# A change to a kernel

A Trainium2 kernel in raw Bass. Each change is traced through the code before it is run; then its result is given, and at the end why.

## The inputs

From the reference program:

~~~python
kernel_name = 'mk_xattn_ffn_d1_seqx_r8_4ef74f'
~~~

The reference program's inputs, by name, type and shape:

~~~text
x: float32 [32, 128, 128]
ctx_1024: float32 [32, 128, 128]
mask_BxS2_bf1: bool [32, 128]
L0_xattn_Wq: float32 [128, 128]
L0_xattn_Wkv: float32 [256, 128]
L0_xattn_Wc: float32 [128, 128]
L0_ffn_router_w: float32 [8, 128]
L0_ffn_w1: float32 [8, 512, 128]
L0_ffn_b1: float32 [8, 512]
L0_ffn_w2: float32 [8, 128, 512]
L0_ffn_b2: float32 [8, 128]
~~~

## The kernel

This version passes the check below. Parts that the changes do not touch are left out, as marked.

~~~python
from contextlib import ExitStack
import concourse.bass as bass
from concourse import mybir
F32 = mybir.dt.float32
BF16 = mybir.dt.bfloat16
U8 = mybir.dt.uint8
ALU = mybir.AluOpType
ACT = mybir.ActivationFunctionType
AX = mybir.AxisListType
P = 128
BATCH, SEQ, D = 32, 128, 128
HEADS = 16
HD = D // HEADS
PAIRS = HEADS // 2
GB = 4
GROUPS = BATCH // GB
GT = GB * SEQ
GH = GB * HEADS
EPS = 1e-5
EXPERTS, FF = 8, 512
FC = FF // P
HALF = P // 2
SLOT = 2 * HD
SIDE_ROW = 6 * SLOT
SHIFT_ROW = SIDE_ROW + 3
ROWS = SIDE_ROW + 6
Q_PARTS = (0, 0, 1, 1, 0, 2)
K_PARTS = (0, 1, 0, 1, 2, 0)
UNITS = HEADS // 4
# ... lines 30 to 36 stand in the diff
    for _ in range(3):
        bits = np.array(rest, np.float32).view(np.uint32)
        top = np.array((int(bits) & 0xFFFF0000), np.uint32).view(np.float32)
        parts.append(float(top))
        rest = np.float32(rest - top)
    return parts
def xattn_ffn(nc, x, ctx_t, mask, mask_t, wq_t, wkv_t, wc_t, router_t, w1_t, b1_t, w2_t, b2, out):
    stack = ExitStack()
    with stack:
        def sb(name, shape, dt=F32):
            return stack.enter_context(nc.sbuf_tensor(name, shape, dt))
        def ps(name, shape, dt=F32):
            return stack.enter_context(nc.psum_tensor(name, shape, dt))
        def sem(name):
            return stack.enter_context(nc.semaphore(name))
# ... lines 52 to 59 stand in the diff
        wkv_sb = sb("wkv_sb", [P, 2 * D])
# ... lines 61 to 68 stand in the diff
        var_eps = sb("var_eps", [P, GB])
        minus_half = sb("minus_half", [P, GB])
        zero = sb("zero", [P, 1])
        rstd = sb("rstd", [P, GB])
        qscale = sb("qscale", [P, GB])
        xq = sb("xq", [P, GB, D])
        xq_t = sb("xq_t", [P, GT])
        q32 = sb("q32", [P, GT])
        k32 = sb("k32", [P, GT])
        qpart = [sb(f"qpart{i}", [P, GT], BF16) for i in range(3)]
# ... lines 79 to 93 stand in the diff
        w1_sb = sb("w1_sb", [P, EXPERTS, FF])
        w2_sb = sb("w2_sb", [P, EXPERTS, FC, D])
        b1_sb = sb("b1_sb", [P, EXPERTS, FC])
        b2_sb = sb("b2_sb", [EXPERTS, D])
        iota_i = sb("iota_i", [P, EXPERTS], mybir.dt.int32)
        iota8 = sb("iota8", [P, EXPERTS])
        logits = sb("logits", [P, GB, EXPERTS])
        chosen = [sb(f"chosen{i}", [P, GB, EXPERTS]) for i in range(2)]
        tmp8 = sb("tmp8", [P, GB, EXPERTS])
        masked = sb("masked", [P, GB, EXPERTS])
        top = [sb(f"top{i}", [P, GB]) for i in range(2)]
        index = sb("index", [P, GB])
        gap = sb("gap", [P, GB])
        ratio = sb("ratio", [P, GB])
# ... lines 108 to 120 stand in the diff
        x_loaded = sem("x_loaded")
# ... lines 122 to 133 stand in the diff
        ln_moments = sem("ln_moments")
        ln_var = sem("ln_var")
        ln_rstd = sem("ln_rstd")
        ln_scale = sem("ln_scale")
        xq_ready = sem("xq_ready")
        xqt_done = sem("xqt_done")
        xqt_copied = sem("xqt_copied")
        q_done = sem("q_done")
        q_copied = sem("q_copied")
        k_done = sem("k_done")
        k_masked = sem("k_masked")
        v_done = sem("v_done")
        v_copied = sem("v_copied")
        q_split = sem("q_split")
        k_split = sem("k_split")
        smax_done = sem("smax_done")
        max_taken = sem("max_taken")
        shift_split = sem("shift_split")
        shift_turned = sem("shift_turned")
        shift_copied = sem("shift_copied")
# ... lines 154 to 159 stand in the diff
        yt_copied = sem("yt_copied")
        proj_done = sem("proj_done")
        resid_done = sem("resid_done")
        out_stored = sem("out_stored")
        router_steps = sem("router_steps")
        ratio_done = sem("ratio_done")
        logits_done = sem("logits_done")
        gate_done = sem("gate_done")
        gate_copied = sem("gate_copied")
        bias_done = sem("bias_done")
        hidden_done = sem("hidden_done")
        gelu_done = sem("gelu_done")
        expert_done = sem("expert_done")
        expert_added = sem("expert_added")
        ffn_loaded = sem("ffn_loaded")
# ... lines 175 to 181 stand in the diff
        @block.sync
        def _(sp):
            sp.dma_start(mask_rows8[:], mask).then_inc(masks_loaded, 16)
            sp.dma_start(mask_cols8[:], mask_t).then_inc(masks_loaded, 16)
            sp.dma_start(xs[:, 0:GB, :], x[:, 0:GB, :]).then_inc(x_loaded, 16)
            sp.dma_start(xs[:, GB:, :], x[:, GB:, :]).then_inc(x_loaded, 16)
            sp.dma_start(wq_sb[:], wq_t).then_inc(weights_loaded, 16)
            sp.dma_start(wkv_sb[:], wkv_t).then_inc(weights_loaded, 16)
            sp.dma_start(wc_sb[:], wc_t).then_inc(weights_loaded, 16)
# ... lines 191 to 246 stand in the diff
        @block.gpsimd
        def _(pool):
            nc.gpsimd.memset(ident[:], 0.0).then_inc(ident_zero, 1)
            nc.gpsimd.memset(ident_b[:], 0.0).then_inc(ident_zero, 1)
            pool.wait_ge(ident_zero, 2)
            for m in (ident, ident_b):
                nc.gpsimd.affine_select(out=m[:], in_=m[:], compare_op=ALU.not_equal, fill=1.0, base=0,
                                        pattern=[[-1, P]], channel_multiplier=1).then_inc(ident_made, 1)
            nc.gpsimd.iota(iota_i[:], [[1, EXPERTS]], base=EXPERTS, channel_multiplier=0).then_inc(ident_made, 1)
# ... lines 256 to 262 stand in the diff
                pool.wait_ge(src_ready, g + 1)
                nc.gpsimd.tensor_tensor(parts[0][:], src[:], no_shift, ALU.add).then_inc(step, 1)
                pool.wait_ge(step, 4 * g + 1)
                nc.gpsimd.tensor_tensor(rest[:], src[:], parts[0][:], ALU.subtract).then_inc(step, 1)
                pool.wait_ge(step, 4 * g + 2)
# ... lines 268 to 285 stand in the diff
        @block.scalar
        def _(act):
            def copy_xqt(g, first=False):
                act.wait_ge(xqt_done, g + 1)
                if not first:
                    act.wait_ge(q_done, g)
                nc.scalar.activation(xq_t[:], prep[:], ACT.Copy).then_inc(xqt_copied, 1)
            def copy_q(g, first=False):
                act.wait_ge(q_done, g + 1)
                if not first:
                    act.wait_ge(q_split, 4 * g)
                nc.scalar.activation(q32[:], prep[:], ACT.Copy).then_inc(q_copied, 1)
# ... lines 298 to 313 stand in the diff
                    act.wait_ge(attn_done, n - 1 + CREDIT)
                w = HEADS * SEQ // 2
                nc.scalar.activation(probs[np_][:, u * w:(u + 1) * w],
                                     sexp[u][:].rearrange("p i h q -> p (i h q)"), ACT.Exp).then_inc(exp_done, 1)
            def copy_yt(n, first):
                act.wait_ge(yt_done, n + 1 + CREDIT)
# ... lines 320 to 355 stand in the diff
                copy_xqt(g + GROUPS, True)
                act.wait_ge(router_steps, ROUTER_STEPS * g + 10)
                nc.scalar.activation(ratio[:], gap[:], ACT.Exp).then_inc(ratio_done, 1)
                act.wait_ge(gate_done, g + 1)
                nc.scalar.activation(gate_t[:], prep[0:EXPERTS, :], ACT.Copy).then_inc(gate_copied, 1)
                for e in range(EXPERTS):
                    for c in range(FC):
                        m = FC * e + c
                        act.wait_ge(hidden_done, EXPERTS * FC * g + m + 1)
                        if e >= 2:
                            act.wait_ge(expert_done, EXPERTS * g + e - 1)
                        nc.scalar.activation(hidden[e % 2][:, c, :], hidden_ps[m % 4], ACT.Gelu,
                                             bias=b1_sb[:, e, c:c + 1]).then_inc(gelu_done, 1)
        @block.tensor
        def _(pe):
            def turn_xq(g):
                pe.wait_ge(xq_ready, GB * (g + 1))
                for b in range(GB):
                    last = nc.tensor.transpose(prep[:, b * SEQ:(b + 1) * SEQ], xq[:, b, :], ident[:])
                last.then_inc(xqt_done, 1)
            def project_q(g):
# ... lines 377 to 396 stand in the diff
                    for hp in range(2):
                        last = nc.tensor.matmul(smax[j % 2][:, i, hp, :], qstack[gp][0:ROWS, 2 * u + i, hp, ks],
                                                kstack[gp][0:ROWS, 2 * u + i, ks], start=True, stop=True)
                last.then_inc(smax_done, 1)
            def scores_for_exp(n, b, gp, u, free):
                if free:
                    pe.wait_ge(exp_done, 2 * n + u - 1)
                ks = slice(b * SEQ, (b + 1) * SEQ)
                for i in range(4):
                    last = nc.tensor.matmul(sexp[u][:, i, :, :], kstack[gp][0:ROWS, 4 * u + i, ks],
                                            qstack[gp][0:ROWS, 4 * u + i, :, ks], start=True, stop=True)
                last.then_inc(sexp_done, 1)
            def attend(n, b, gp, first):
                pe.wait_ge(exp_done, 2 * n + 2)
# ... lines 411 to 426 stand in the diff
            for g in range(2):
                if g:
                    pe.wait_ge(q_copied, g)
                project_k(g, g)
                pe.wait_ge(k_masked, g + 1)
                turn_xq(g)
                project_q(g)
# ... lines 434 to 489 stand in the diff
            with pe.Fori(0, GROUPS) as g:
                turn_xq(g + GROUPS)
                pe.wait_ge(xqt_copied, g + GROUPS + 1)
                for b in range(GB):
                    last = nc.tensor.matmul(tail[:, b * EXPERTS:(b + 1) * EXPERTS], xq_t[:, b * SEQ:(b + 1) * SEQ],
                                            router_sb[:], start=True, stop=True)
                last.then_inc(logits_done, 1)
                def up(e):
                    for c in range(FC):
                        m = FC * e + c
                        if m >= 4:
                            pe.wait_ge(gelu_done, EXPERTS * FC * g + m - 3)
                        nc.tensor.matmul(hidden_ps[m % 4], w1_sb[:, e, c * P:(c + 1) * P], xq_t[:],
                                         start=True, stop=True).then_inc(hidden_done, 1)
                def down(e):
                    pe.wait_ge(gelu_done, EXPERTS * FC * g + FC * (e + 1))
                    if e >= 2:
                        pe.wait_ge(expert_added, (EXPERTS + 1) * GB * g + GB * e)
                    for b in range(GB):
                        for c in range(FC):
                            last = nc.tensor.matmul(expert_ps[e % 2][:, b, :], hidden[e % 2][:, c, b * SEQ:(b + 1) * SEQ],
                                                    w2_sb[:, e, c, :], start=(c == 0), stop=(c == FC - 1))
                    last.then_inc(expert_done, 1)
                up(0)
                pe.wait_ge(router_steps, ROUTER_STEPS * (g + 1) + 1)
                for b in range(GB):
                    last = nc.tensor.transpose(prep[0:EXPERTS, b * SEQ:(b + 1) * SEQ], gate[:, b, :], ident[:])
                last.then_inc(gate_done, 1)
                pe.wait_ge(gate_copied, g + 1)
                for b in range(GB):
                    last = nc.tensor.matmul(tail[:, b * D:(b + 1) * D], gate_t[:, b * SEQ:(b + 1) * SEQ], b2_sb[:],
                                            start=True, stop=True)
                last.then_inc(bias_done, 1)
# ... lines 523 to 525 left out
                    down(e)
        @block.vector
        def _(dve):
            steps = [0]
            def step(ins):
                steps[0] += 1
                ins.then_inc(mask_prep, 1)
            dve.sem_inc(resid_done, CREDIT)
            dve.wait_ge(masks_loaded, 32)
            step(nc.vector.tensor_copy(mask_rows[:], mask_rows8[:]))
            step(nc.vector.tensor_scalar(mask_cols[:], mask_cols8[:], float(HD) ** -0.5, None, ALU.mult))
            step(nc.vector.memset(key_terms[:, 3:6, :], 1.0))
# ... lines 538 to 543 stand in the diff
                step(nc.vector.tensor_copy(query_terms[:, s, :], mask_rows[:]))
            def layernorm_stats(g, done=0):
                for b in range(GB):
                    nc.vector.bn_stats(stats[:, b, :], xs[:, GB * g + b, :]).then_inc(ln_stats, 1)
                dve.wait_ge(ln_stats, GB * (g + done + 1))
                mean_sum, mean_diff, moment_sum, diff_sq = (ln_tmp[:, i, :] for i in range(4))
                nc.vector.tensor_tensor(mean_sum, stats[:, :, 1], stats[:, :, 4], ALU.add).then_inc(ln_moments, 1)
                nc.vector.tensor_tensor(mean_diff, stats[:, :, 1], stats[:, :, 4], ALU.subtract).then_inc(ln_moments, 1)
                nc.vector.tensor_tensor(moment_sum, stats[:, :, 2], stats[:, :, 5], ALU.add).then_inc(ln_moments, 1)
                dve.wait_ge(ln_moments, 6 * (g + done) + 3)
                nc.vector.tensor_scalar(mean[:], mean_sum, 0.5, None, ALU.mult).then_inc(ln_moments, 1)
                nc.vector.scalar_tensor_tensor(out=diff_sq, in0=mean_diff, scalar=0.25, in1=mean_diff,
# ... lines 556 to 559 left out
            def layernorm_apply(g, first=False, done=0):
                dve.wait_ge(ln_rstd, g + done + 1)
                if done:
                    nc.vector.tensor_copy(qscale[:], rstd[:]).then_inc(ln_scale, 1)
                else:
                    nc.vector.tensor_tensor(qscale[:], rstd[:], mask_cols[:, bass.ds(GB * g, GB)], ALU.mult).then_inc(ln_scale, 1)
                dve.wait_ge(ln_scale, g + done + 1)
                if not first:
                    dve.wait_ge(xqt_done, g + done)
                for b in range(GB):
                    nc.vector.tensor_scalar(xq[:, b, :], xs[:, GB * g + b, :], mean[:, b:b + 1], qscale[:, b:b + 1],
# ... lines 571 to 604 stand in the diff
                dve.wait_ge(proj_done, n + 1 + CREDIT)
                nc.vector.tensor_tensor(xs[:, n, :], xs[:, n, :], tail[:, 0:D], ALU.add).then_inc(resid_done, 1)
            dve.wait_ge(x_loaded, 32)
            for g in range(2):
# ... lines 609 to 636 stand in the diff
            nc.vector.tensor_copy(iota8[:], iota_i[:]).then_inc(router_steps, 1)
            with dve.Fori(0, GROUPS) as g:
                dve.wait_ge(resid_done, BATCH + CREDIT)
                layernorm_stats(g, GROUPS)
                layernorm_apply(g, False, GROUPS)
                count = [0]
                def did(ins, wait=True):
                    count[0] += 1
                    ins.then_inc(router_steps, 1)
                    if wait:
                        dve.wait_ge(router_steps, ROUTER_STEPS * g + count[0] + 1)
# ... lines 648 to 651 left out
                did(nc.vector.tensor_copy(logits[:], tail[:, 0:GB * EXPERTS].rearrange("p (b e) -> p b e", b=GB)))
                for k, src in enumerate((logits, masked)):
                    did(nc.vector.tensor_reduce(top[k][:], src[:], AX.X, ALU.max))
                    if k:
                        did(nc.vector.tensor_tensor(gap[:], top[1][:], top[0][:], ALU.subtract))
                    did(nc.vector.tensor_tensor(tmp8[:], src[:], wide(top[k]), ALU.is_equal))
# ... lines 658 to 667 left out
                did(nc.vector.reciprocal(share[0][:], index[:]))
# ... lines 669 to 674 left out
                for b in range(GB):
                    nc.vector.tensor_tensor(xs[:, GB * g + b, :], xs[:, GB * g + b, :], tail[:, b * D:(b + 1) * D],
# ... lines 677 to 684 left out
def kernel(x, ctx_1024, mask_BxS2_bf1, L0_xattn_Wq, L0_xattn_Wkv, L0_xattn_Wc, L0_ffn_router_w, L0_ffn_w1, L0_ffn_b1,
# ... lines 686 to 692 left out
    def pair_columns(w_t):
        return w_t.reshape(D, PAIRS, 2, HD).transpose(0, 2, 3, 1).reshape(D, D)
    x, ctx = np.asarray(x), np.asarray(ctx_1024)
    mask = np.asarray(mask_BxS2_bf1).view(np.uint8)
    wkv_t = np.asarray(L0_xattn_Wkv).T
    arrays = {
        "x": lay(x.transpose(1, 0, 2)),
        "ctx_t": lay(ctx.transpose(2, 0, 1).reshape(D, BATCH * SEQ)),
        "mask": lay(mask.reshape(GROUPS, GT)),
# ... lines 702 to 707 left out
        "b1_t": lay(np.asarray(L0_ffn_b1).reshape(EXPERTS, FC, P).transpose(2, 0, 1)),
        "w2_t": lay(np.asarray(L0_ffn_w2).reshape(EXPERTS, D, FC, P).transpose(3, 0, 2, 1)),
# ... lines 710 to 714 left out
    out = nc.dram_tensor("out_dram", (SEQ, BATCH, D), mb.dt.float32, kind="ExternalOutput").ap()
# ... lines 716 to 718 left out
~~~

## The check

Each version is built for the chip and then run in the instruction-level simulator with its race detector on. The run must end, and the outputs must be finite and agree with the reference within bounds. A version can fail by a data race, a semaphore race, a deadlock, NaN or inf, wrong values, a read of memory that it has not written, or a refusal by the build. The simulator fills memory that was never written with NaN and refuses most reads of bytes that still belong to an earlier tile.

## Change 1, to the kernel above

~~~diff
--- before.py
+++ after.py
@@ -30,7 +30,10 @@
 UW = 4 * SEQ
 ROUTER_STEPS = 19
 CREDIT = 1
-S1_SPREAD = (6, 5, 5, 0)
+RING = 3
+LOOPED = 6
+SHIFT_COLS = 6
+HEADROOM = 32
 def bf16_parts(value):
     import numpy as np
     rest, parts = np.float32(value), []
@@ -52,8 +55,6 @@
         xs = sb("xs", [P, BATCH, D])
         mask_rows8 = sb("mask_rows8", [GROUPS, GT], U8)
         mask_rows = sb("mask_rows", [GROUPS, GT], BF16)
-        key_terms = sb("key_terms", [GROUPS, 6, GT], BF16)
-        query_terms = sb("query_terms", [GROUPS, 6, GT], BF16)
         mask_cols8 = sb("mask_cols8", [P, BATCH], U8)
         mask_cols = sb("mask_cols", [P, BATCH])
         wq_sb = sb("wq_sb", [P, D])
@@ -61,8 +62,8 @@
         wc_sb = sb("wc_sb", [P, D])
         ident = sb("ident", [P, P])
         ident_b = sb("ident_b", [P, P], BF16)
-        ctx_sb = [sb(f"ctx{i}", [P, GT]) for i in range(2)]
-        kmask = [sb(f"kmask{i}", [P, GT], BF16) for i in range(2)]
+        ctx_sb = [sb(f"ctx{i}", [P, GT]) for i in range(RING)]
+        kmask = [sb(f"kmask{i}", [P, GT], BF16) for i in range(RING)]
         stats = sb("stats", [P, GB, 6])
         mean = sb("mean", [P, GB])
         ln_tmp = sb("ln_tmp", [P, 4, GB])
@@ -79,15 +80,17 @@
         kpart = [sb(f"kpart{i}", [P, GT], BF16) for i in range(3)]
         qrest = sb("qrest", [P, GT])
         krest = sb("krest", [P, GT])
-        qstack = [sb(f"qstack{i}", [P, PAIRS, 2, GT], BF16) for i in range(2)]
-        kstack = [sb(f"kstack{i}", [P, PAIRS, GT], BF16) for i in range(2)]
-        negmax = sb("negmax", [P, PAIRS, 2, GB])
-        shift = sb("shift", [P, 3, GH], BF16)
-        shift_rest = sb("shift_rest", [P, GH])
-        shift_t = sb("shift_t", [P, 2, SEQ], BF16)
+        qstack = [sb(f"qstack{i}", [P, PAIRS, 2, GT], BF16) for i in range(RING)]
+        kstack = [sb(f"kstack{i}", [P, PAIRS, GT], BF16) for i in range(RING)]
+        negmax = sb("negmax", [P, PAIRS, 2])
+        shift = [sb(f"shift{i}", [P, SHIFT_COLS, HEADS], BF16) for i in range(2)]
+        shift_rest = sb("shift_rest", [P, HEADS])
+        shift_t = [sb(f"shift_t{i}", [3 * HEADS, SEQ], BF16) for i in range(2)]
         probs = [sb(f"probs{i}", [P, HEADS * SEQ]) for i in range(2)]
-        values = [sb(f"values{i}", [P, GB, HEADS, HD + 1]) for i in range(2)]
+        key_terms, query_terms = (t[0:GROUPS, 0:3 * GT].bitcast(BF16).rearrange("g (s t) -> g s t", s=6) for t in probs)
+        values = [sb(f"values{i}", [P, GB, HEADS, HEADROOM]) for i in range(RING)]
         denom = sb("denom", [P, HEADS])
+        attn_t = sb("attn_t", [P, HEADS // 4, SEQ])
         y = sb("y", [P, HEADS, HD])
         y_t = sb("y_t", [P, SEQ])
         router_sb = sb("router_sb", [P, EXPERTS])
@@ -108,13 +111,14 @@
         share = [sb(f"share{i}", [P, GB]) for i in range(2)]
         gate = sb("gate", [P, GB, EXPERTS])
         gate_t = sb("gate_t", [EXPERTS, GT])
-        hidden = [sb(f"hidden{i}", [P, FC, GT]) for i in range(2)]
+        hidden = [probs[i][:].rearrange("p (c t) -> p c t", c=FC) for i in range(2)]
         smax = [ps(f"smax{i}", [P, 2, 2, SEQ]) for i in range(2)]
         sexp = [ps(f"sexp{i}", [P, 4, 2, SEQ]) for i in range(2)]
         prep = ps("prep", [P, GT])
         tail = ps("tail", [P, GT])
         shift_ps = prep[:].bitcast(BF16)
-        attn_ps = tail[:, 0:HEADS * (HD + 1)].rearrange("p (h c) -> p h c", c=HD + 1)
+        attn_ps = tail[:].rearrange("p (h q) -> p h q", q=SEQ)
+        heads_ps = tail[:].rearrange("p (h c) -> p h c", c=HEADROOM)
         key_terms_d = nc.dram_tensor("key_terms_d", [GROUPS, 6, GT], BF16, kind="Internal").ap()
         query_terms_d = nc.dram_tensor("query_terms_d", [GROUPS, 6, GT], BF16, kind="Internal").ap()
         mask_d = nc.dram_tensor("mask_d", [GROUPS, GT], BF16, kind="Internal").ap()
@@ -122,12 +126,13 @@
         weights_loaded = sem("weights_loaded")
         masks_loaded = sem("masks_loaded")
         terms_stored = sem("terms_stored")
-        ctx_loaded = [sem(f"ctx_loaded{i}") for i in range(2)]
-        stacks_loaded = [sem(f"stacks_loaded{i}") for i in range(2)]
-        shift_loaded = sem("shift_loaded")
+        ctx_loaded = [sem(f"ctx_loaded{i}") for i in range(RING)]
+        stacks_loaded = [sem(f"stacks_loaded{i}") for i in range(RING)]
+        shift_loaded = [sem(f"shift_loaded{i}") for i in range(2)]
         ident_zero = sem("ident_zero")
         ident_made = sem("ident_made")
         cleared = sem("cleared")
+        shift_cleared = sem("shift_cleared")
         values_set = sem("values_set")
         mask_prep = sem("mask_prep")
         ln_stats = sem("ln_stats")
@@ -154,6 +159,8 @@
         sexp_done = sem("sexp_done")
         exp_done = sem("exp_done")
         attn_done = sem("attn_done")
+        attn_copied = sem("attn_copied")
+        heads_done = sem("heads_done")
         denom_done = sem("denom_done")
         y_ready = sem("y_ready")
         yt_done = sem("yt_done")
@@ -175,7 +182,9 @@
         STACK_DMAS = len(K_PARTS) + 2 * len(Q_PARTS) + 2
         neg = bf16_parts(-1e9)
         def stacks_ready(eng, g, gp):
-            eng.wait_ge(stacks_loaded[gp], 16 * STACK_DMAS * ((g - gp) // 2 + 1))
+            eng.wait_ge(stacks_loaded[gp], 16 * STACK_DMAS * ((g - gp) // RING + 1))
+        def ctx_ready(eng, g, gp):
+            eng.wait_ge(ctx_loaded[gp], 32 * ((g - gp) // RING + 1))
         hidden_ps = [sexp[i][:].rearrange("p i h q -> p (i h q)")[:, k * GT:(k + 1) * GT] for i in range(2) for k in range(2)]
         expert_ps = [smax[i][:].rearrange("p i h q -> p (i h) q") for i in range(2)]
         block = stack.enter_context(nc.Block())
@@ -191,56 +200,67 @@
             for dst, src in ((router_sb, router_t), (w1_sb, w1_t), (w2_sb, w2_t), (b1_sb, b1_t), (b2_sb, b2)):
                 sp.dma_start(dst[:], src).then_inc(ffn_loaded, 16)
             sp.wait_ge(mask_prep, 10)
-            sp.dma_start(key_terms_d, key_terms[:]).then_inc(terms_stored, 16)
-            sp.dma_start(query_terms_d, query_terms[:]).then_inc(terms_stored, 16)
+            sp.dma_start(key_terms_d, key_terms).then_inc(terms_stored, 16)
+            sp.dma_start(query_terms_d, query_terms).then_inc(terms_stored, 16)
             sp.dma_start(mask_d, mask_rows[:]).then_inc(terms_stored, 16)
             sp.wait_ge(terms_stored, 48)
             def load_ctx(g, gp):
                 sp.dma_start(ctx_sb[gp][:], ctx_t[:, bass.ds(g * GT, GT)]).then_inc(ctx_loaded[gp], 16)
                 sp.dma_start(kmask[gp][:], mask_d[bass.ds(g, 1), :].to_broadcast([P, GT])).then_inc(ctx_loaded[gp], 16)
-            def stack_keys(gp):
-                for slot, part in enumerate(K_PARTS):
-                    rows = kstack[gp][SLOT * slot:SLOT * (slot + 1)]
-                    sp.dma_start(rows, kpart[part][:]).then_inc(stacks_loaded[gp], 16)
-            def stack_queries(gp):
-                for slot, part in enumerate(Q_PARTS):
-                    for hp in range(2):
-                        row = SLOT * slot + HD * hp
-                        sp.dma_start(qstack[gp][row:row + HD, :, hp, :],
-                                     qpart[part][HALF * hp:HALF * (hp + 1), :]).then_inc(stacks_loaded[gp], 16)
-            def load_stacks(g, gp, reuse):
-                if reuse:
-                    sp.wait_ge(sexp_done, 8 * (g - 1))
+            def stack_part(gp, part, step, g):
+                sp.wait_ge(k_split if step == "k" else q_split, 4 * g + (1, 3, 4)[part])
+                for slot in range(len(K_PARTS)):
+                    if step == "k" and K_PARTS[slot] == part:
+                        sp.dma_start(kstack[gp][SLOT * slot:SLOT * (slot + 1)], kpart[part][:]).then_inc(stacks_loaded[gp], 16)
+                    if step == "q" and Q_PARTS[slot] == part:
+                        for hp in range(2):
+                            row = SLOT * slot + HD * hp
+                            sp.dma_start(qstack[gp][row:row + HD, :, hp, :],
+                                         qpart[part][HALF * hp:HALF * (hp + 1), :]).then_inc(stacks_loaded[gp], 16)
+            def load_terms(g, gp):
                 for tile, terms, copies in ((kstack[gp], key_terms_d, PAIRS), (qstack[gp], query_terms_d, HEADS)):
                     src = terms[bass.ds(g, 1), :, :].rearrange("g s t -> (g s) t").rearrange("s (o t) -> s o t", o=1)
                     sp.dma_start(tile[SIDE_ROW:ROWS], src.to_broadcast([6, copies, GT])).then_inc(stacks_loaded[gp], 16)
-                sp.wait_ge(k_split, 4 * (g + 1))
-                stack_keys(gp)
-                sp.wait_ge(q_split, 4 * (g + 1))
-                stack_queries(gp)
-            def load_shift(g, gp):
-                sp.wait_ge(shift_copied, 2 * (g + 1))
-                rows = qstack[gp][SHIFT_ROW:ROWS].rearrange("s i h t -> s (i h t)")
-                sp.dma_start(rows[0:2, :], shift_t[:, 0, :]).then_inc(shift_loaded, 16)
-                sp.dma_start(rows[2:3, :], shift_t[0:GH, 1, :]).then_inc(shift_loaded, 16)
+            def load_shift(n, g, gp, b):
+                sp.wait_ge(shift_copied, n + 1)
+                rows = qstack[gp][SHIFT_ROW:ROWS].rearrange("s i h t -> s (i h) t")
+                sp.dma_start(rows[:, :, b * SEQ:(b + 1) * SEQ], shift_t[b % 2][:]).then_inc(shift_loaded[b % 2], 16)
             load_ctx(0, 0)
             load_ctx(1, 1)
-            sp.wait_ge(cleared, 2)
-            load_stacks(0, 0, False)
-            load_stacks(1, 1, False)
-            load_shift(0, 0)
+            sp.wait_ge(cleared, RING)
+            for g in range(2):
+                load_terms(g, g)
+                for side in "kq":
+                    for part in range(3):
+                        stack_part(g, part, side, g)
+            for b in range(GB - 1):
+                load_shift(b, 0, 0, b)
             def group(g, gp, next_group, second_next):
+                ahead, two_ahead = (gp + 1) % RING, (gp + 2) % RING
                 if second_next:
-                    sp.wait_ge(v_copied, g + 1)
-                    load_ctx(g + 2, gp)
+                    load_ctx(g + 2, two_ahead)
+                    sp.wait_ge(sexp_done, 8 * g + 2)
+                    load_terms(g + 2, two_ahead)
+                load_shift(GB * g + 3, g, gp, 3)
                 if second_next:
-                    load_stacks(g + 2, gp, True)
+                    for part in range(3):
+                        stack_part(two_ahead, part, "k", g + 2)
                 if next_group:
-                    load_shift(g + 1, 1 - gp)
-            with sp.Fori(0, GROUPS // 2 - 1) as it:
-                for gp in range(2):
-                    group(2 * it + gp, gp, True, True)
+                    load_shift(GB * g + 4, g + 1, ahead, 0)
+                if second_next:
+                    stack_part(two_ahead, 0, "q", g + 2)
+                if next_group:
+                    load_shift(GB * g + 5, g + 1, ahead, 1)
+                if second_next:
+                    for part in (1, 2):
+                        stack_part(two_ahead, part, "q", g + 2)
+                if next_group:
+                    load_shift(GB * g + 6, g + 1, ahead, 2)
+            with sp.Fori(0, LOOPED // RING) as it:
+                for gp in range(RING):
+                    group(RING * it + gp, gp, True, True)
             group(GROUPS - 2, 0, True, False)
+            group(GROUPS - 1, 1, False, False)
             sp.wait_ge(expert_added, GROUPS * (EXPERTS + 1) * GB)
             sp.dma_start(out, xs[:]).then_inc(out_stored, 16)
             sp.wait_ge(out_stored, 16)
@@ -256,7 +276,7 @@
             nc.gpsimd.memset(minus_half[:], -0.5).then_inc(ident_made, 1)
             nc.gpsimd.memset(zero[:], 0.0).then_inc(ident_made, 1)
             pool.wait_ge(ident_made, 5)
-            for i in range(2):
+            for i in range(RING):
                 nc.gpsimd.memset(values[i][:], 1.0).then_inc(values_set, 1)
             no_shift = zero[:].to_broadcast([P, GT])
             def split(g, src, parts, rest, src_ready, step):
@@ -268,18 +288,18 @@
                 nc.gpsimd.tensor_tensor(parts[1][:], rest[:], no_shift, ALU.add).then_inc(step, 1)
                 pool.wait_ge(step, 4 * g + 3)
                 nc.gpsimd.tensor_tensor(parts[2][:], rest[:], parts[1][:], ALU.subtract).then_inc(step, 1)
-            def splits(g, reuse):
+            def splits(g, gp, reuse):
                 pool.wait_ge(ln_var, g + 1)
                 nc.gpsimd.tensor_tensor(rstd[:], var_eps[:], minus_half[:], ALU.pow).then_inc(ln_rstd, 1)
                 if reuse:
-                    stacks_ready(pool, g - 1, reuse - 1)
+                    stacks_ready(pool, g - 1, (gp - 1) % RING)
                 split(g, k32, kpart, krest, k_masked, k_split)
                 split(g, q32, qpart, qrest, q_copied, q_split)
-            splits(0, 0)
-            splits(1, 1)
-            with pool.Fori(0, GROUPS // 2 - 1) as it:
-                for gp in range(2):
-                    splits(2 * it + gp + 2, 2 - gp)
+            splits(0, 0, False)
+            splits(1, 1, True)
+            with pool.Fori(0, LOOPED // RING) as it:
+                for gp in range(RING):
+                    splits(RING * it + gp + 2, (gp + 2) % RING, True)
             with pool.Fori(0, GROUPS) as g:
                 pool.wait_ge(ln_var, GROUPS + g + 1)
                 nc.gpsimd.tensor_tensor(rstd[:], var_eps[:], minus_half[:], ALU.pow).then_inc(ln_rstd, 1)
@@ -298,16 +318,19 @@
             def copy_v(g, gp, first=False):
                 act.wait_ge(v_done, g + 1)
                 if not first:
-                    act.wait_ge(attn_done, 4 * (g - 1) + CREDIT)
+                    act.wait_ge(attn_done, 4 * (g - 1))
                 nc.scalar.activation(values[gp][:, :, :, 0:HD],
                                      prep[:].rearrange("p (b h d) -> p b h d", b=GB, d=HD),
                                      ACT.Copy).then_inc(v_copied, 1)
-            def copy_shift(g, first=False):
-                act.wait_ge(shift_turned, g + 1)
-                if not first:
-                    act.wait_ge(shift_loaded, 32 * g)
-                nc.scalar.activation(shift_t[:, 0, :], shift_ps[:, 0:SEQ], ACT.Copy).then_inc(shift_copied, 1)
-                nc.scalar.activation(shift_t[0:GH, 1, :], shift_ps[0:GH, SEQ:2 * SEQ], ACT.Copy).then_inc(shift_copied, 1)
+            def copy_shift(n, b, first=False):
+                act.wait_ge(shift_turned, n + 1)
+                if not first:
+                    act.wait_ge(shift_loaded[b % 2], 16 * ((n - b % 2) // 2))
+                nc.scalar.activation(shift_t[b % 2][:], shift_ps[0:3 * HEADS, 0:SEQ], ACT.Copy).then_inc(shift_copied, 1)
+            def copy_attn(n):
+                act.wait_ge(attn_done, n + 1 + CREDIT)
+                act.wait_ge(heads_done, n + CREDIT)
+                nc.scalar.activation(attn_t[:], attn_ps, ACT.Copy).then_inc(attn_copied, 1)
             def exp(n, np_, u, free):
                 act.wait_ge(sexp_done, 2 * n + u + 1)
                 if free:
@@ -320,36 +343,36 @@
                 if not first:
                     act.wait_ge(proj_done, n + CREDIT)
                 nc.scalar.activation(y_t[:], tail[:, 0:SEQ], ACT.Copy).then_inc(yt_copied, 1)
-            act.wait_ge(values_set, 2)
+            act.wait_ge(values_set, RING)
             for g in range(2):
                 copy_xqt(g, g == 0)
                 copy_q(g, g == 0)
             copy_v(0, 0, True)
-            copy_shift(0, True)
+            for b in range(GB - 1):
+                copy_shift(b, b, b < 2)
             for u in range(2):
                 exp(0, 0, u, False)
-            def group(g, gp, next_group, second_next, start=False):
+            def group(g, gp, next_group, second_next):
                 for b in range(GB):
                     n = GB * g + b
-                    last = b == GB - 1 and not next_group
-                    if b == GB - 1:
-                        if next_group:
-                            copy_shift(g + 1)
-                        copy_yt(n, False)
-                    if not last:
+                    more = b < GB - 1 or next_group
+                    copy_attn(n)
+                    if more:
                         exp(n + 1, (b + 1) % 2, 0, True)
-                    if b < GB - 1:
-                        copy_yt(n, False)
-                    if not last:
+                    if b == 0 or next_group:
+                        copy_shift(n + 3, (b + 3) % GB)
+                    copy_yt(n, False)
+                    if more:
                         exp(n + 1, (b + 1) % 2, 1, True)
-                    if b == 0 and next_group:
-                        copy_v(g + 1, 1 - gp, False)
                     if b == 1 and second_next:
                         copy_xqt(g + 2)
+                    if b == 1 and second_next:
                         copy_q(g + 2)
-            with act.Fori(0, GROUPS // 2 - 1) as it:
-                for gp in range(2):
-                    group(2 * it + gp, gp, True, True)
+                    if b == 3 and next_group:
+                        copy_v(g + 1, (gp + 1) % RING)
+            with act.Fori(0, LOOPED // RING) as it:
+                for gp in range(RING):
+                    group(RING * it + gp, gp, True, True)
             group(GROUPS - 2, 0, True, False)
             group(GROUPS - 1, 1, False, False)
             with act.Fori(0, GROUPS) as g:
@@ -377,20 +400,20 @@
                 pe.wait_ge(xqt_copied, g + 1)
                 nc.tensor.matmul(prep[:], wq_sb[:], xq_t[:], start=True, stop=True).then_inc(q_done, 1)
             def project_k(g, gp):
-                pe.wait_ge(ctx_loaded[gp], 32 * ((g - gp) // 2 + 1))
+                ctx_ready(pe, g, gp)
                 nc.tensor.matmul(prep[:], wkv_sb[:, 0:D], ctx_sb[gp][:], start=True, stop=True).then_inc(k_done, 1)
             def project_v(g, gp):
                 for b in range(GB):
                     last = nc.tensor.matmul(prep[:, b * D:(b + 1) * D], ctx_sb[gp][:, b * SEQ:(b + 1) * SEQ],
                                             wkv_sb[:, D:2 * D], start=True, stop=True)
                 last.then_inc(v_done, 1)
-            def turn_shift(g):
-                pe.wait_ge(shift_split, 4 * (g + 1))
-                nc.tensor.transpose(shift_ps[:, 0:SEQ], shift[:, 0:2, :].rearrange("p s c -> p (s c)"), ident_b[:])
-                nc.tensor.transpose(shift_ps[0:GH, SEQ:2 * SEQ], shift[:, 2, :], ident_b[:]).then_inc(shift_turned, 1)
+            def turn_shift(n, b):
+                pe.wait_ge(shift_split, 4 * (n + 1))
+                nc.tensor.transpose(shift_ps[0:SHIFT_COLS * HEADS, 0:SEQ], shift[b % 2][:].rearrange("p s c -> p (s c)"),
+                                    ident_b[:]).then_inc(shift_turned, 1)
             def scores_for_max(g, gp, j, free):
                 b, u = divmod(j, UNITS)
-                if free:
+                if free or j >= 2:
                     pe.wait_ge(max_taken, 4 * UNITS * g + j - 1)
                 ks = slice(b * SEQ, (b + 1) * SEQ)
                 for i in range(2):
@@ -411,16 +434,22 @@
                 if not first:
                     pe.wait_ge(resid_done, n + CREDIT)
                 for h in range(HEADS):
-                    last = nc.tensor.matmul(attn_ps[:, h, :], probs[b % 2][:, h * SEQ:(h + 1) * SEQ],
-                                            values[gp][:, b, h, :], start=True, stop=True)
+                    rows = slice(HEADROOM * (h % 4), HEADROOM * (h % 4 + 1))
+                    last = nc.tensor.matmul(attn_ps[rows, h // 4, :], values[gp][:, b, h, :],
+                                            probs[b % 2][:, h * SEQ:(h + 1) * SEQ], start=True, stop=True)
                 last.then_inc(attn_done, 1)
+            def turn_heads(n):
+                pe.wait_ge(attn_copied, n + 1)
+                for c in range(HEADS // 4):
+                    last = nc.tensor.transpose(tail[:, c * P:(c + 1) * P], attn_t[:, c, :], ident[:])
+                last.then_inc(heads_done, 1)
             def turn_y(n):
                 pe.wait_ge(y_ready, n + 1)
                 nc.tensor.transpose(tail[:, 0:SEQ], y[:].rearrange("p h d -> p (h d)"), ident[:]).then_inc(yt_done, 1)
             def project_y(n):
                 pe.wait_ge(yt_copied, n + 1)
                 nc.tensor.matmul(tail[:, 0:D], y_t[:], wc_sb[:], start=True, stop=True).then_inc(proj_done, 1)
-            for begun in (attn_done, yt_done, proj_done):
+            for begun in (attn_done, heads_done, yt_done, proj_done):
                 pe.sem_inc(begun, CREDIT)
             pe.wait_ge(weights_loaded, 48)
             pe.wait_ge(ident_made, 2)
@@ -434,56 +463,62 @@
             pe.wait_ge(q_copied, 2)
             project_v(0, 0)
             stacks_ready(pe, 0, 0)
-            for j in range(4 * UNITS):
-                scores_for_max(0, 0, j, j >= 2)
-            pe.wait_ge(v_copied, 1)
-            turn_shift(0)
-            pe.wait_ge(shift_loaded, 32)
+            for b in range(GB):
+                for u in range(UNITS):
+                    scores_for_max(0, 0, UNITS * b + u, False)
+                if b:
+                    pe.wait_ge(v_copied, 1) if b == 1 else pe.wait_ge(shift_copied, b - 1)
+                    turn_shift(b - 1, b - 1)
+            pe.wait_ge(shift_loaded[0], 16)
             for u in range(2):
                 scores_for_exp(0, 0, 0, u, False)
-            def group(g, gp, next_group, second_next, start=False):
-                j = 0
+            def group(g, gp, next_group, second_next):
+                ahead, two_ahead = (gp + 1) % RING, (gp + 2) % RING
                 for b in range(GB):
                     n = GB * g + b
-                    attend(n, b, gp, start and b == 0)
-                    ngp, nb = (gp, b + 1) if b < GB - 1 else (1 - gp, 0)
                     more = b < GB - 1 or next_group
-                    if b == GB - 1 and next_group:
-                        turn_shift(g + 1)
-                    if b < GB - 1:
+                    ngp, nb = (gp, b + 1) if b < GB - 1 else (ahead, 0)
+                    attend(n, b, gp, False)
+                    if more:
+                        pe.wait_ge(shift_loaded[nb % 2], 16 * ((n + 1 - nb % 2) // 2 + 1))
                         scores_for_exp(n + 1, nb, ngp, 0, True)
-                    turn_y(n)
                     if next_group:
                         if b == 0:
-                            stacks_ready(pe, g + 1, 1 - gp)
-                        for _ in range(S1_SPREAD[b]):
-                            scores_for_max(g + 1, 1 - gp, j, True)
-                            j += 1
-                    if b < GB - 1:
+                            stacks_ready(pe, g + 1, ahead)
+                        for u in range(2):
+                            scores_for_max(g + 1, ahead, UNITS * b + u, True)
+                    turn_heads(n)
+                    if b == 0:
+                        pe.wait_ge(v_copied, g + 1)
+                    elif b == 1 and second_next:
+                        pe.wait_ge(k_masked, g + 3)
+                    elif b == 2 and second_next:
+                        pe.wait_ge(q_copied, g + 3)
+                    elif next_group:
+                        pe.wait_ge(shift_copied, n + 3)
+                    if b == 0 or next_group:
+                        turn_shift(n + 3, (b + 3) % GB)
+                    if more:
                         scores_for_exp(n + 1, nb, ngp, 1, True)
+                    if next_group:
+                        scores_for_max(g + 1, ahead, UNITS * b + 2, True)
+                    turn_y(n)
+                    if b < 2 and second_next or b == 3 and next_group:
+                        pe.wait_ge(shift_copied, n + 4)
+                    if b == 0 and second_next:
+                        project_k(g + 2, two_ahead)
+                    if b == 1 and second_next:
+                        turn_xq(g + 2)
+                    if b == 3 and next_group:
+                        project_v(g + 1, ahead)
+                    if next_group:
+                        scores_for_max(g + 1, ahead, UNITS * b + 3, True)
                     project_y(n)
-                    if b == 0 and next_group:
-                        pe.wait_ge(shift_copied, 2 * (g + 1))
-                        project_v(g + 1, 1 - gp)
-                        if second_next:
-                            pe.wait_ge(v_copied, g + 2)
-                            project_k(g + 2, gp)
                     if b == 1 and second_next:
-                        pe.wait_ge(k_masked, g + 3)
-                        turn_xq(g + 2)
                         project_q(g + 2)
-                    if b == 2 and next_group:
-                        if second_next:
-                            pe.wait_ge(q_copied, g + 3)
-                        else:
-                            pe.wait_ge(v_copied, g + 2)
-                    if b == GB - 1 and next_group:
-                        pe.wait_ge(shift_loaded, 32 * (g + 2))
-                        for u in range(2):
-                            scores_for_exp(n + 1, nb, ngp, u, True)
-            with pe.Fori(0, GROUPS // 2 - 1) as it:
-                for gp in range(2):
-                    group(2 * it + gp, gp, True, True)
+            with pe.Fori(0, LOOPED // RING) as it:
+                for gp in range(RING):
+                    group(RING * it + gp, gp, True, True)
             group(GROUPS - 2, 0, True, False)
             group(GROUPS - 1, 1, False, False)
             pe.wait_ge(ffn_loaded, 5 * 16)
@@ -538,6 +573,8 @@
             step(nc.vector.memset(query_terms[:, 3:6, :], 0.0))
             dve.wait_ge(mask_prep, 4)
             for i in range(2):
+                nc.vector.memset(shift[i][:], 0.0).then_inc(shift_cleared, 1)
+            for i in range(RING):
                 nc.vector.memset(qstack[i][:].bitcast(mybir.dt.uint32), 0).then_inc(cleared, 1)
             for s in range(3):
                 step(nc.vector.tensor_scalar(key_terms[:, s, :], mask_rows[:], -neg[s], neg[s], ALU.mult, ALU.add))
@@ -571,34 +608,35 @@
                                             ALU.subtract, ALU.mult).then_inc(xq_ready, 1)
             def mask_k(g, gp, first=False):
                 dve.wait_ge(k_done, g + 1)
-                dve.wait_ge(ctx_loaded[gp], 32 * ((g - gp) // 2 + 1))
+                ctx_ready(dve, g, gp)
                 if not first:
                     dve.wait_ge(k_split, 4 * g)
                 nc.vector.tensor_tensor(k32[:], prep[:], kmask[gp][:], ALU.mult).then_inc(k_masked, 1)
             def take_max(g, j):
                 b, u = divmod(j, UNITS)
                 dve.wait_ge(smax_done, 4 * UNITS * g + j + 1)
-                dst = negmax[:, 2 * u:2 * u + 2, :, b]
+                dst = negmax[:, 2 * u:2 * u + 2, :]
                 nc.vector.tensor_reduce(dst, smax[j % 2][:], AX.X, ALU.max, negate=True).then_inc(max_taken, 1)
-            def split_shift(g, first=False):
-                dve.wait_ge(max_taken, 4 * UNITS * (g + 1))
-                if not first:
-                    dve.wait_ge(shift_turned, g)
-                src = negmax[:].rearrange("p i h b -> p (i h b)")
-                nc.vector.tensor_copy(shift[:, 0, :], src).then_inc(shift_split, 1)
-                dve.wait_ge(shift_split, 4 * g + 1)
-                nc.vector.tensor_tensor(shift_rest[:], src, shift[:, 0, :], ALU.subtract).then_inc(shift_split, 1)
-                dve.wait_ge(shift_split, 4 * g + 2)
-                nc.vector.tensor_copy(shift[:, 1, :], shift_rest[:]).then_inc(shift_split, 1)
-                dve.wait_ge(shift_split, 4 * g + 3)
-                nc.vector.tensor_tensor(shift[:, 2, :], shift_rest[:], shift[:, 1, :], ALU.subtract).then_inc(shift_split, 1)
+            def split_shift(n, b, first=False):
+                dve.wait_ge(max_taken, UNITS * (n + 1))
+                if not first:
+                    dve.wait_ge(shift_turned, n - 1)
+                src = negmax[:].rearrange("p i h -> p (i h)")
+                part = shift[b % 2]
+                nc.vector.tensor_copy(part[:, 0, :], src).then_inc(shift_split, 1)
+                dve.wait_ge(shift_split, 4 * n + 1)
+                nc.vector.tensor_tensor(shift_rest[:], src, part[:, 0, :], ALU.subtract).then_inc(shift_split, 1)
+                dve.wait_ge(shift_split, 4 * n + 2)
+                nc.vector.tensor_copy(part[:, 1, :], shift_rest[:]).then_inc(shift_split, 1)
+                dve.wait_ge(shift_split, 4 * n + 3)
+                nc.vector.tensor_tensor(part[:, 2, :], shift_rest[:], part[:, 1, :], ALU.subtract).then_inc(shift_split, 1)
             def normalise(n, first=False):
-                dve.wait_ge(attn_done, n + 1 + CREDIT)
-                nc.vector.reciprocal(denom[:], attn_ps[:, :, HD]).then_inc(denom_done, 1)
+                dve.wait_ge(heads_done, n + 1 + CREDIT)
+                nc.vector.reciprocal(denom[:], heads_ps[:, :, HD]).then_inc(denom_done, 1)
                 dve.wait_ge(denom_done, n + 1)
                 if not first:
                     dve.wait_ge(yt_done, n + CREDIT)
-                nc.vector.tensor_tensor(y[:], attn_ps[:, :, 0:HD],
+                nc.vector.tensor_tensor(y[:], heads_ps[:, :, 0:HD],
                                         denom[:].rearrange("p (h o) -> p h o", o=1).to_broadcast([P, HEADS, HD]),
                                         ALU.mult).then_inc(y_ready, 1)
             def residual(n):
@@ -609,28 +647,30 @@
                 layernorm_stats(g)
                 mask_k(g, g, g == 0)
                 layernorm_apply(g, g == 0)
-            for j in range(4 * UNITS):
-                take_max(0, j)
-            split_shift(0, True)
-            def group(g, gp, next_group, second_next, start=False):
-                j = 0
+            dve.wait_ge(shift_cleared, 2)
+            for b in range(GB):
+                for u in range(UNITS):
+                    take_max(0, UNITS * b + u)
+                split_shift(b, b, b < 2)
+            def group(g, gp, next_group, second_next):
                 for b in range(GB):
                     n = GB * g + b
-                    normalise(n, start and b == 0)
                     if next_group:
-                        for _ in range(S1_SPREAD[b]):
-                            take_max(g + 1, j)
-                            j += 1
-                        if b == 2:
-                            split_shift(g + 1)
+                        for u in range(2):
+                            take_max(g + 1, UNITS * b + u)
+                    normalise(n)
+                    if next_group:
+                        for u in range(2, UNITS):
+                            take_max(g + 1, UNITS * b + u)
+                        split_shift(n + GB, b)
                     residual(n)
                     if b == 0 and second_next:
                         layernorm_stats(g + 2)
-                        mask_k(g + 2, gp)
+                        mask_k(g + 2, (gp + 2) % RING)
                         layernorm_apply(g + 2)
-            with dve.Fori(0, GROUPS // 2 - 1) as it:
-                for gp in range(2):
-                    group(2 * it + gp, gp, True, True)
+            with dve.Fori(0, LOOPED // RING) as it:
+                for gp in range(RING):
+                    group(RING * it + gp, gp, True, True)
             group(GROUPS - 2, 0, True, False)
             group(GROUPS - 1, 1, False, False)
             assert steps[0] == 10
~~~

### Trace

1. The diff, in order.
   - Constants: `RING = 3`, `LOOPED = 6`, `SHIFT_COLS = 6`, `HEADROOM = 32`.
   - SBUF: `ctx_sb`, `kmask`, `qstack`, `kstack` and `values` become rings of three. `negmax` holds one batch. `shift` and `shift_t` are double-buffered. `attn_t` is new. The terms and `hidden` alias `probs`.
   - PSUM: `attn_ps` and `heads_ps` are two views of `tail`.
   - Semaphores: `shift_loaded` per parity, plus `shift_cleared`, `attn_copied` and `heads_done`.
   - Sync: `stack_part`, `load_terms`, per-batch `load_shift`. Pool: `splits` takes `gp`.
   - Scalar: per-batch `copy_shift`, new `copy_attn`, `copy_v` moved to the end of b = 3.
   - Tensor: attention output is now head-major, new `turn_heads`, shift turns per batch, and the waits around `prep` rearranged.
   - Vector: `take_max` and `split_shift` per batch; `normalise` reads `heads_ps`.

2. Space. Per partition, the large items are:
   - xs 16384, stacks 73728, values 24576, probs 16384, w1 and w2 32768;
   - ctx and kmask 9216, the bf16 parts 6144, q32, k32, xq and xq_t 8192, the rests 4096, attn_t 2048, gate_t 2048.

   With the small items this comes to about 204,000 bytes against roughly 212,992 usable, a margin of more than 5 KiB. PSUM stays at 2 + 4 + 1 + 1 banks.

3. Aliases. `t[0:GROUPS, 0:3 * GT].bitcast(BF16)` gives 3072 = 6·512 elements, which is right. Does an `exp` overwrite the terms before they are stored? Sync waits `terms_stored` 48 before the stack loads. `scores_for_exp` follows `stacks_ready`, and `exp` follows `sexp_done`, so the store comes first. `hidden` needs 4·512 = 2048 fp32 values, the size of `probs`; its first Gelu writes follow matmuls issued after the last `attend`.

4. Attention layout. Head h writes 32 partitions at 32·(h % 4), in column block h // 4. The Trainium skill's TensorE page allows column tiles starting at 0/32/64/96. Each matmul has `start=True` with no accumulation to disturb. After the transpose, chunk c column 32j + k is head 4c + j, which matches `heads_ps` with c = 32. Columns 8 to 31 of `values` are ones from the memset, so column `HD` is the denominator.

5. The `tail` chain. After `attend(n)` `attn_done` is n + 2, as `copy_attn` expects. `heads_done >= n + 1` protects `attn_t`. `turn_heads` waits `attn_copied` n + 1. `normalise` waits `heads_done` n + 2. `turn_y` waits `y_ready`, and the next `attend` waits `resid_done` n + 1. Every handover on this bank has its own wait.

6. Shift pieces. `split_shift(n)` waits `shift_turned` n − 1, so turn n − 2 has released that parity. `negmax` is rewritten only after the wait on 4n + 2, which covers both of its readers. `copy_shift(2, 2)` waits `shift_loaded[0]` 16 and `copy_shift(4, 0)` waits 32, so one DMA is in flight per semaphore. The 48 rows of `shift_t` are s·16 + (pair, half), in the order of destination `[3, 16, 128]`. Columns 3 to 5 of `shift` are zeroed under `shift_cleared`.

7. Stack ring. Group g loads slot (gp + 2) % 3, last used by group g − 1, whose exp scores end at `sexp_done` 8g; the wait is 8g + 2. The DMA count is 2 + 6 + 12 = 20 = `STACK_DMAS`. The part thresholds 1, 3, 4 match the four steps of `split`. The scores for max of a batch precede its shift, and later batches use other columns.

8. Does the sync order deadlock? At g = 0: `load_shift(3)` needs the turn at b = 0. The key parts need `mask_k(2)` after `residual(0)`. `load_shift(4)` is needed by PE at b = 3. Query part 0 needs `copy_q(2)` at the end of b = 1, and `load_shift(5)` is needed at n = 4. No edge points backward.

9. `prep` in a middle group, g = 1:
   - b = 0: `v_copied` 2, then turn 7, then `shift_copied` 8, then `project_k(3)`.
   - b = 1: `k_masked` 4, then turn 8, then `shift_copied` 9, then `turn_xq(3)` and `project_q(3)`.
   - b = 2: `q_copied` 4, then turn 9.
   - b = 3: `shift_copied` 10, then turn 10, then `shift_copied` 11, then `project_v(2)`.

   These hold. In group 0, turn 3 waits only `v_copied` 1 although turn 2 is the latest user of `prep`. The copy of turn 2 comes before `exp(0, …)` on ScalarE, whose `exp_done` PE has waited. The skill calls that queue strict FIFO, so this edge rests on in-order completion there.

10. `values`: who orders `copy_v` before `attend`? The removed code waited `v_copied` g + 2 inside group g (at b = 0 or b = 2), before group g + 1 attended. In the new group the only such wait is `pe.wait_ge(v_copied, g + 1)` at b = 0. It stands after `attend(n, b, gp, False)` and `turn_heads(n)`.

11. Run the boundary from group 0 to group 1. ScalarE at n = 3 issues `copy_attn(3)`, `exp(4, 0, 0)`, `copy_shift(6)`, `copy_yt(3)`, `exp(4, 0, 1)`, and only then `copy_v(1, 1)`, which writes `values[1][:, :, :, 0:HD]`. PE at n = 3 issues `project_v(1, 1)`, a max score and `project_y(3)`. At n = 4 it enters `attend(4, 0, 1, False)`.

12. Could the waits of `attend(4)` cover that write? `exp_done >= 10` is met by `exp(4, 0, 1)`, the tenth exp, which precedes `copy_v(1)` on ScalarE. So even in-order completion gives nothing about the later copy. `resid_done >= 5` comes from `residual(3)`, which follows `proj_done`, which follows `yt_copied` 4, again earlier on ScalarE. `project_y(3)` waits only that same copy. PE has waited `v_copied` only up to 1.

13. So the read of `values[1]` by `attend(4)` and the write by `copy_v(1)` have no edge between them. The matmuls can read the memset ones or a half-written tile. Groups 2 to 7 repeat the pattern on slots 2, 0, 1, 2, 0, 1. Group 0 is safe because the prefix waits `v_copied` 1 before turn 0.

14. Forecast. Layout, counts, space and the deadlock checks hold. The missing `v_copied` edge at n = 4 is present on every schedule, and the race detector should report it before any output is compared. Wrong values could follow from it but rank behind it.

Verdict before the run: it fails with a data race (chance of passing: 5 in 100).

### Result

The version failed with a data race.

~~~text
RaceCondition: Single-core race (core 0)
READ(values1) without proper synchronization with prior op WRITE(values1) which is Activation instruction #33, but this READ is only synchronized with Activation instructions through #32.
Prior Instruction I-700 : ACT Activation wait:S[attn_done]>=R[Activation_tmp_574] out=[dt.float32@values1_set:[[2048, 128], [32, 64], [1, 8]]] in=[dt.float32@prep_set:[[512, 128], [1, 512]], 0, 1, 0] func=ActivationFunctionType.Copy  update:S[v_copied]++1
Current Instruction I-1773 :  PE Matmult wait:S[resid_done]>=R[PE_tmp_1770] out=[dt.float32@tail_set:[[512, 32], [1, 128]]] in=[dt.float32@probs0_set:[[2048, 128], [1, 128]], dt.float32@values1_set:[[2048, 128], [1, 32]]] start_tensor_calc=True stop_tensor_calc=True tile_size=(128, 32) tile_position=(0, 0) 
~~~

## Trying a fix

Steps 10 to 13 found this: the Matmult READ of `values1` by `attend(4)` is ordered only through Activation #32, `exp(4, 0, 1)`, and `copy_v(1, 1)` is #33. PE needs `v_copied` at `g + 1` before each group's first attend.

~~~diff
--- before.py
+++ after.py
@@ -479,4 +479,6 @@
                     more = b < GB - 1 or next_group
                     ngp, nb = (gp, b + 1) if b < GB - 1 else (ahead, 0)
+                    if b == 0:
+                        pe.wait_ge(v_copied, g + 1)
                     attend(n, b, gp, False)
                     if more:
~~~

The new wait puts `copy_v(g)` before every matmul that reads its slot, in the loop and in both final groups. `project_v(g)` was issued at b = 3 of the previous group, and so were the scores and transposes that ScalarE needs before the copy, so no cycle appears. Space and counts stay. The later `v_copied` wait becomes redundant but harmless. The remaining risk is a second fault beyond n = 4, which the first stop may have hidden. Chance of passing: 84 in 100.

The patched version passed the check.

The run confirms that the added edge closes the race and brings no deadlock or second fault that the check finds; the patched version was not run on a chip. The patch cures the fault and keeps every part of the change. PE may now wait for `copy_v` before a group's first `attend`. The later `v_copied` wait at b = 0 asks for the same count again and could be dropped. No other place needs the same edge.

## Why change 1 failed

The rule comes from the message and the code: a read of what another engine wrote needs a wait that covers the write, directly or through other engines' waits, and the wait has to stand ahead of the read in the reader's own queue. Before the change, PE waited `v_copied` g + 2 inside group g, ahead of the next group's first `attend`. The Trainium skill's overview says engines run in parallel and order themselves only through semaphores, so on a chip the matmuls may read old values; how often is not run.

The trace in hindsight. The forecast was right, by the true cause. Steps 10 to 12 decided it. One number in step 5 is off: `attend(n)` waits `resid_done` n + 1 (n + `CREDIT`), so the next `attend`, for n + 1, waits n + 2; the handover itself holds. Recounted: 10 exps through n = 4, `resid_done` 1 + 4 = 5, 20 stack DMAs, shift turns 7 to 10 in group 1.

Step 9's doubt about turn 3 rested on ScalarE finishing in order. The patched version leaves that turn as it was and passes, so the detector accepts turn 3 as ordered. The passing run also speaks for the space and deadlock checks of steps 2 and 8, since the patch adds only one wait to that code.

To carry over. When a software pipeline is rescheduled and a producer or its wait moves within the loop body, compare each consumer at the first iteration after the boundary with the producer's place in its own queue; a wait placed after the consumer does not protect that consumer.
